# A change to a kernel

A Trainium2 kernel in Tile for eight cores. Each change is traced through the code before it is run; then its result is given, and at the end why.

## The inputs

From the reference program:

~~~python
kernel_name = 'mk_seq_postln_d1_jaxref_r8_99d7b2'
~~~

The reference program's inputs, by name, type and shape, before any split over the cores:

~~~text
L0_attn_x: bfloat16 [32, 256, 128]
L0_attn_qkv_w: bfloat16 [384, 128]
L0_attn_qkv_b: bfloat16 [384]
L0_attn_proj_w: bfloat16 [128, 128]
L0_attn_proj_b: bfloat16 [128]
L0_ffn_ln1_w: bfloat16 [128]
L0_ffn_c_attn_w: bfloat16 [128, 384]
L0_ffn_c_proj_w: bfloat16 [128, 128]
L0_ffn_ln2_w: bfloat16 [128]
L0_ffn_router_w: bfloat16 [128, 8]
L0_ffn_w1: bfloat16 [128, 2048]
L0_ffn_w2: bfloat16 [2048, 128]
~~~

## The kernel

This version passes the check below. Lines that stand in the diff are not repeated here, as marked.

~~~python
import math
import numpy as np
import ml_dtypes
from concourse import mybir
import concourse.bass as bass
BF = mybir.dt.bfloat16
F16 = mybir.dt.float16
F32 = mybir.dt.float32
U32 = mybir.dt.uint32
ALU = mybir.AluOpType
ACTF = mybir.ActivationFunctionType
AX = mybir.AxisListType
NB = 4
SC = 1.0 / math.sqrt(8.0)
EPS = 1e-5
def input_shard_spec():
    return {"L0_attn_x": (("core_a", "core_b", "hbm"), None, None)}
def _consts():
    bf = ml_dtypes.bfloat16
    c = {}
    perm = np.zeros((128, 256), np.float32)
    perm[:, :128] = np.eye(128)
    for i in range(64):
        perm[2 * i + 1, 128 + 2 * i] = -1.0
        perm[2 * i, 128 + 2 * i + 1] = 1.0
    pos = np.arange(256, dtype=np.float64)
    inv = 1.0 / 10000.0 ** (np.arange(0, 8, 2) / 8.0)
    ang = pos[:, None] * inv[None, :]
    cos = np.repeat(np.cos(ang), 2, axis=1)
    sin = np.repeat(np.sin(ang), 2, axis=1)
    cs = np.stack([cos[:, ::1], sin[:, ::1]], 1).reshape(2, 128, 16).transpose(1, 0, 2).reshape(128, 32)
    r = np.arange(128)
    mk = np.zeros((128, 6), np.float32)
    for j in range(2):
        mk[:, j] = (r // 16) % 2 == j
    for j in range(4):
        mk[:, 2 + j] = (r // 8) % 4 == j
    hm = np.zeros((128, 8, 8), np.float32)
    for h in range(8):
        hm[h * 16 : h * 16 + 8, h, :] = 1.0
    iota = np.tile(np.arange(8, dtype=np.float32), (128, 1))
    c["cf"] = np.concatenate([cs, mk, hm.reshape(128, 64), iota], 1).astype(np.float32)
    tri = (r[None, :] >= r[:, None]).astype(np.float32)
    pool = np.zeros((128, 8), np.float32)
    pool[r, r % 8] = 1.0
    ones0 = np.zeros((128, 128), np.float32)
    ones0[0] = 1.0
    c["cb"] = np.concatenate([np.eye(128, dtype=np.float32), perm, ones0], 1).astype(bf)
    c["cb2"] = np.concatenate([np.tile(tri, (1, 4)), pool], 1).astype(bf)
    il = np.zeros((128, 2, 2, 128), np.float16)
    for t in range(2):
        for s in range(2):
            for p in range(128):
                q = 2 * p + s - 128 * t
                if 0 <= q < 128:
                    il[q, t, s, p] = 1.0
    c["ch"] = np.concatenate([np.eye(128, dtype=np.float16), il.reshape(128, 512)], 1)
    return c
def kernel(tc, ins, outs):
    nc = tc.nc
    out = outs[0]
    ins = {k: v[tuple(slice(None) for _ in v.shape)] for k, v in ins.items()}
    x = ins["L0_attn_x"]
    cst = {k: nc.inline_tensor(v, name="c_" + k) for k, v in _consts().items()}
    V, S, G, T, SY = nc.vector, nc.scalar, nc.gpsimd, nc.tensor, nc.sync
# ... lines 66 to 77 stand in the diff
            eng.dma_start(out=t[:], in_=ap)
            return t
        xs = pp.tile([128, 8, 128], BF, name="xs")
        xr = x.rearrange("b (t p) c -> p b t c", p=128)
        xsv = xs[:].rearrange("p (b t) c -> p b t c", t=2)
        SY.dma_start(out=xsv[:, 0], in_=xr[:, 0])
        cb = load("cb", cst["cb"][:, :], [128, 512], BF, S)
        qkvw = cp.tile([128, 3, 128], BF, name="qkvw")
        SY.dma_start(out=qkvw[:], in_=ins["L0_attn_qkv_w"].rearrange("(k p) c -> p k c", p=128))
        braw = cp.tile([1, 512], BF, name="braw")
        qkvb = ins["L0_attn_qkv_b"]
        S.dma_start(out=braw[:, 0:384], in_=qkvb.unsqueeze(0))
        cf = load("cf", cst["cf"][:, :], [128, 110], F32, S)
        ch = load("ch", cst["ch"][:, :], [128, 640], F16)
        cb2 = load("cb2", cst["cb2"][:, :], [128, 520], BF)
        SY.dma_start(out=xsv[:, 1:4], in_=xr[:, 1:4])
        ident, perm, ones0 = cb[:, 0:128], cb[:, 128:384], cb[:, 384:512]
        ident16, ilv = ch[:, 0:128], ch[:, 128:640].rearrange("p (t s q) -> p t s q", t=2, s=2)
        csv, mk, hm, iota8 = cf[:, 0:32].rearrange("p (t k d) -> p t k d", t=2, k=2), cf[:, 32:38], cf[:, 38:102], cf[:, 102:110]
        tri, pool8 = cb2[:, 0:512], cb2[:, 512:520]
        bvcol = cp.tile([128, 1], BF, name="bvcol")
        SY.dma_start(out=bvcol[:], in_=qkvb[256:384].unsqueeze(1))
        pw = cp.tile([128, 128], BF, name="pw")
        SY.dma_start(out=pw[:], in_=ins["L0_attn_proj_w"][:, :])
        pbraw = cp.tile([1, 128], BF, name="pbraw")
        SY.dma_start(out=pbraw[:], in_=ins["L0_attn_proj_b"].unsqueeze(0))
        lnw = cp.tile([128, 2], BF, name="lnw")
        SY.dma_start(out=lnw[:, 0:1], in_=ins["L0_ffn_ln1_w"].unsqueeze(1))
        SY.dma_start(out=lnw[:, 1:2], in_=ins["L0_ffn_ln2_w"].unsqueeze(1))
        caw = cp.tile([128, 384], BF, name="caw")
        SY.dma_start(out=caw[:], in_=ins["L0_ffn_c_attn_w"][:, :])
        cpw = cp.tile([128, 128], BF, name="cpw")
        SY.dma_start(out=cpw[:], in_=ins["L0_ffn_c_proj_w"][:, :])
        rtw = cp.tile([128, 8], BF, name="rtw")
        SY.dma_start(out=rtw[:], in_=ins["L0_ffn_router_w"][:, :])
        w1 = cp.tile([128, 2048], BF, name="w1")
        SY.dma_start(out=w1[:], in_=ins["L0_ffn_w1"][:, :])
        w2 = cp.tile([128, 16, 128], BF, name="w2")
        SY.dma_start(out=w2[:], in_=ins["L0_ffn_w2"].rearrange("(k p) c -> p k c", p=128))
        lnwf = cp.tile([128, 2], F32, name="lnwf")
        mhalf = cp.tile([128, 2], F32, name="mhalf")
        econ = cp.tile([128, 2], F32, name="econ")
        caws = cp.tile([128, 384], F16, name="caws")
        w1s = cp.tile([128, 2048], F16, name="w1s")
        rtws = cp.tile([128, 8], F16, name="rtws")
# ... lines 123 to 398 stand in the diff
                T.matmul(ps[:, k, :], lhsT=caws[:, 128 * k : 128 * k + 128], rhs=xf, start=True, stop=True)
            qk2 = wp.tile([128, 2, 256], F16, name="qk2")
# ... lines 401 to 575 stand in the diff
~~~

## The check

Each version is built for the chip and then run in the instruction-level simulator with its race detector on. The run must end, and the outputs must be finite and agree with the reference within bounds. A version can fail by a data race, a semaphore race, a deadlock, NaN or inf, wrong values, a read of memory that it has not written, or a refusal by the build. The simulator fills memory that was never written with NaN and refuses most reads of bytes that still belong to an earlier tile. Tile gives a tile its slot at its first write; tiles of one tag take their slots in the order in which the code first writes them, while other ready work may be reordered; a deadlock over slots is found when the kernel is built.

## Change 1, to the kernel above

~~~diff
--- before.py
+++ after.py
@@ -66,12 +66,13 @@
     with (
         tc.sbuf_pool(name="const", bufs=1) as cp,
         tc.sbuf_pool(name="pers", bufs=1) as pp,
-        tc.sbuf_pool(name="work", bufs=2) as wp,
+        tc.sbuf_pool(name="work", bufs=3) as wp,
         tc.sbuf_pool(name="ptile", bufs=6) as ptp,
         tc.sbuf_pool(name="hpool", bufs=6) as hp,
         tc.psum_pool(name="psS", bufs=2) as psS,
         tc.psum_pool(name="psA", bufs=1) as psA,
-        tc.psum_pool(name="psM", bufs=3) as psM,
+        tc.psum_pool(name="psM", bufs=2) as psM,
+        tc.psum_pool(name="psZ", bufs=1) as psZ,
     ):
         def load(name, ap, shape, dt, eng=SY):
             t = cp.tile(shape, dt, name=name)
@@ -123,276 +124,301 @@
         sh1 = cp.tile([128, 1], F32, name="sh1")
         sh2 = cp.tile([128, 1], F32, name="sh2")
         brow = cp.tile([128, 512], BF, name="brow")
-        G.memset(brow[:], 0.0)
-        qka, kwa, cna, kq1, kq2, va = [], [], [], [], [], []
-        def setup(i):
-            eng = V if i == 0 else G
-            if i < 2:
-                t = pp.tile([128, 2, 32, 16], F16, name=f"qka{i}")
-                eng.memset(t[:], 0.0)
-                eng.memset(t[:, :, 16:32, 8:9], 1.0)
-                qka.append(t)
-                for lst, nm in ((kwa, "kwa"), (cna, "cna")):
-                    t = pp.tile([128, 2, 16, 16], F16, name=f"{nm}{i}")
-                    G.memset(t[:], 0.0)
-                    lst.append(t)
-            if i < 3:
-                t = pp.tile([128, 2, 4, 256], F16, name=f"kq1{i}")
-                (V if i == 0 else G).memset(t[:], 0.0)
-                kq1.append(t)
-        def setup2(i):
-            t = pp.tile([128, 4, 256], F16, name=f"kq2{i}")
-            G.memset(t[:], 0.0)
-            kq2.append(t)
+        va = []
         for i in range(8):
             t = pp.tile([128, 2, 16, 9], F16, name=f"va{i}")
             va.append(t)
         rl_all = pp.tile([128, 8, 32], F32, name="rl_all")
         xT = pp.tile([128, 8, 128], BF, name="xT")
-        def x_transpose(b):
-            pt = psM.tile([128, 2, 128], BF, name="m")
-            for t in range(2):
-                T.transpose(pt[:, t, :], xs[:, 2 * b + t, :], ident)
-            V.tensor_copy(out=xT[:, 2 * b : 2 * b + 2, :], in_=pt[:])
-        setup(0)
-        V.tensor_copy(out=brow[0:1, 0:256], in_=braw[:, 0:256])
-        V.tensor_scalar(out=brow[0:1, 256:512:2], in0=braw[:, 1:256:2], scalar1=-1.0, scalar2=None, op0=ALU.mult)
-        V.tensor_copy(out=brow[0:1, 257:512:2], in_=braw[:, 0:256:2])
-        x_transpose(0)
         wcat = cp.tile([128, 512], BF, name="wcat")
         wv = cp.tile([128, 128], BF, name="wv")
-        pt = psM.tile([128, 512], F32, name="m")
-        for k in range(2):
-            T.matmul(pt[:, 256 * k : 256 * k + 256], lhsT=qkvw[:, k, :], rhs=perm, start=True, stop=True)
-        for k in range(2):
-            (V.tensor_copy if k == 0 else S.copy)(
-                out=wcat[:].rearrange("p (s k c) -> p k s c", s=2, k=2)[:, k],
-                in_=pt[:].rearrange("p (k s c) -> p k s c", s=2, k=2)[:, k],
-            )
         pwT = cp.tile([128, 128], F16, name="pwT")
         prow = cp.tile([128, 128], F16, name="prow")
-        def prep_wv():
-            pt = psM.tile([128, 128], BF, name="m")
-            T.transpose(pt[:], qkvw[:, 2, :], ident)
-            V.tensor_copy(out=wv[:], in_=pt[:])
-        def prep_late():
-            G.memset(mhalf[:], -0.5)
-            G.memset(econ[:], math.e)
-            G.memset(sh2[:], -20.0)
-            G.memset(prow[:], 0.0)
-            pt = psM.tile([128, 128], BF, name="m")
-            T.transpose(pt[:], pw[:], ident)
-            V.tensor_copy(out=pwT[:], in_=pt[:])
-            pt = psM.tile([1, 128], F32, name="m")
-            T.matmul(pt[:], lhsT=bvcol[:], rhs=pwT[:], start=True, stop=True)
-            V.tensor_tensor(out=prow[0:1, :], in0=pt[:], in1=pbraw[:], op=ALU.add)
-            G.tensor_copy(out=lnwf[:], in_=lnw[:])
-            G.tensor_scalar(out=caws[:], in0=caw[:], scalar1=lnwf[:, 0:1], scalar2=1.0, op0=ALU.mult, op1=ALU.mult)
-        def prep_moe():
-            G.tensor_scalar(out=rtws[:], in0=rtw[:], scalar1=lnwf[:, 1:2], scalar2=1.0, op0=ALU.mult, op1=ALU.mult)
-            for k in range(4):
-                G.tensor_scalar(out=w1s[:, 512 * k : 512 * k + 512], in0=w1[:, 512 * k : 512 * k + 512],
-                                scalar1=lnwf[:, 1:2], scalar2=1.0, op0=ALU.mult, op1=ALU.mult)
-        x1s, xn1T, z2s, xn2T, gates = {}, {}, {}, {}, {}
-        qms, vas = {}, {}
+        qka = [pp.tile([128, 2, 32, 16], F16, name=f"qka{i}") for i in range(2)]
+        kwa = [pp.tile([128, 2, 16, 16], F16, name=f"kwa{i}") for i in range(2)]
+        cna = [pp.tile([128, 2, 16, 16], F16, name=f"cna{i}") for i in range(2)]
+        kq1 = [pp.tile([128, 2, 4, 256], F16, name=f"kq1{i}") for i in range(3)]
+        kq2 = [pp.tile([128, 4, 256], F16, name=f"kq2{i}") for i in range(4)]
+        qms = [pp.tile([128, 2, 2, 256], F16, name=f"qm{i}") for i in range(3)]
+        qm2s = [pp.tile([128, 4, 256], F16, name=f"qm2{i}") for i in range(3)]
+        x1s = [pp.tile([128, 2, 128], F16, name=f"x1{i}") for i in range(4)]
+        xn1T = [pp.tile([128, 2, 128], F16, name=f"xn1T{i}") for i in range(4)]
+        xn2T = [pp.tile([128, 2, 128], F16, name=f"xn2T{i}") for i in range(4)]
+        z2s = [pp.tile([128, 2, 128], F16, name=f"z2{i}") for i in range(4)]
+        gates = [pp.tile([128, 8, 2], F32, name=f"gt{i}") for i in range(4)]
+        fins = [pp.tile([128, 2, 128], BF, name=f"fin{i}") for i in range(4)]
+        everys = [pp.tile([128, 8, 256], BF, name=f"every{i}") for i in range(4)]
+        avs, zps = {}, {}
+        def qka_init(i, eng):
+            eng.memset(qka[i][:], 0.0)
+            eng.memset(qka[i][:, :, 16:32, 8:9], 1.0)
         def rstd(dst, var, n):
             e = wp.tile([128, n], F32, name="rse")
             G.tensor_scalar(out=e[:], in0=var, scalar1=EPS, scalar2=1.0, op0=ALU.add, op1=ALU.mult)
             G.tensor_tensor(out=dst, in0=e[:], in1=mhalf[:, 0:n], op=ALU.pow)
+        def prep_late():
+            G.memset(prow[:], 0.0)
+            G.tensor_copy(out=lnwf[:], in_=lnw[:])
+            pt = psM.tile([128, 128], BF, name="m")
+            T.transpose(pt[:], pw[:], ident)
+            V.tensor_copy(out=pwT[:], in_=pt[:])
+            yield
+            pt = psM.tile([1, 128], F32, name="m")
+            T.matmul(pt[:], lhsT=bvcol[:], rhs=pwT[:], start=True, stop=True)
+            V.tensor_tensor(out=prow[0:1, :], in0=pt[:], in1=pbraw[:], op=ALU.add)
+            G.tensor_scalar(out=caws[:], in0=caw[:], scalar1=lnwf[:, 0:1], scalar2=1.0, op0=ALU.mult, op1=ALU.mult)
+            yield
+        def prep_moe():
+            G.tensor_scalar(out=rtws[:], in0=rtw[:], scalar1=lnwf[:, 1:2], scalar2=1.0, op0=ALU.mult, op1=ALU.mult)
+            for k in range(8):
+                G.tensor_scalar(out=w1s[:, 256 * k : 256 * k + 256], in0=w1[:, 256 * k : 256 * k + 256],
+                                scalar1=lnwf[:, 1:2], scalar2=1.0, op0=ALU.mult, op1=ALU.mult)
+                yield
+        def zero(eng, *aps):
+            for ap in aps:
+                eng.memset(ap, 0.0)
+                yield
         def stageA1(b):
-            pb = b % 2
-            if b > 0:
-                x_transpose(b)
-            qk = qka[pb]
+            qk, kw, cn, kq, vb = qka[b % 2], kwa[b % 2], cna[b % 2], kq1[b % 3], va[b]
             E = V if b == 0 else G
-            kq, vb = kq1[b % 3], va[b]
-            G.memset(vb[:, :, :, 8:9], 1.0)
+            copy = S.copy if b < 2 else V.tensor_copy
+            pt = psM.tile([128, 2, 128], BF, name="m")
+            for t in range(2):
+                T.transpose(pt[:, t, :], xs[:, 2 * b + t, :], ident)
+            V.tensor_copy(out=xT[:, 2 * b : 2 * b + 2, :], in_=pt[:])
+            if b == 0:
+                pt = psM.tile([128, 512], F32, name="m")
+                for k in range(2):
+                    T.matmul(pt[:, 256 * k : 256 * k + 256], lhsT=qkvw[:, k, :], rhs=perm, start=True, stop=True)
+                for k in range(2):
+                    (V.tensor_copy if k == 0 else S.copy)(
+                        out=wcat[:].rearrange("p (s k c) -> p k s c", s=2, k=2)[:, k],
+                        in_=pt[:].rearrange("p (k s c) -> p k s c", s=2, k=2)[:, k],
+                    )
+            yield
             for t in range(2):
                 ps = psM.tile([128, 512], F32, name="m")
                 T.matmul(ps[:], lhsT=xT[:, 2 * b + t, :], rhs=wcat[:], start=True, stop=False)
                 T.matmul(ps[:], lhsT=ones0, rhs=brow[:], start=False, stop=True)
-                t1 = wp.tile([128, 256], F32, name="t1")
-                t2 = wp.tile([128, 256], F32, name="t2")
-                V.tensor_tensor(out=t1[:].rearrange("p (h d) -> p h d", d=8), in0=ps[:, 0:256].rearrange("p (h d) -> p h d", d=8), in1=csv[:, t, 0, :].unsqueeze(1).to_broadcast([128, 32, 8]), op=ALU.mult)
-                V.tensor_tensor(out=t2[:].rearrange("p (h d) -> p h d", d=8), in0=ps[:, 256:512].rearrange("p (h d) -> p h d", d=8), in1=csv[:, t, 1, :].unsqueeze(1).to_broadcast([128, 32, 8]), op=ALU.mult)
-                E.tensor_tensor(
-                    out=qk[:, t, :, 0:8],
-                    in0=t1[:].rearrange("p (h d) -> p h d", d=8),
-                    in1=t2[:].rearrange("p (h d) -> p h d", d=8),
-                    op=ALU.add,
-                )
-            yield
+                t1 = wp.tile([128, 32, 8], F32, name="t1")
+                t2 = wp.tile([128, 32, 8], F32, name="t2")
+                for k, tk in enumerate((t1, t2)):
+                    V.tensor_tensor(
+                        out=tk[:], in0=ps[:, 256 * k : 256 * k + 256].rearrange("p (h d) -> p h d", d=8),
+                        in1=csv[:, t, k, :].unsqueeze(1).to_broadcast([128, 32, 8]), op=ALU.mult)
+                E.tensor_tensor(out=qk[:, t, :, 0:8], in0=t1[:], in1=t2[:], op=ALU.add)
+                if b > 0:
+                    yield
+            if b == 0:
+                pt = psZ.tile([128, 128], BF, name="z")
+                T.transpose(pt[:], qkvw[:, 2, :], ident)
+                S.copy(out=wv[:], in_=pt[:])
+            kk = qk[:, :, 16:32, 0:8]
+            sq = wp.tile([128, 2, 16, 8], F32, name="sq")
+            E.tensor_tensor(out=sq[:], in0=kk, in1=kk, op=ALU.mult)
+            if b > 0:
+                yield
             ps = psM.tile([128, 4, 256], F16, name="m")
             for t in range(2):
                 for k in range(4):
                     T.transpose(
                         ps[:, k, 128 * t : 128 * t + 128],
-                        qk[:, t, 8 * k : 8 * k + 8, :].rearrange("p h e -> p (h e)"),
-                        ident16,
-                    )
+                        qk[:, t, 8 * k : 8 * k + 8, :].rearrange("p h e -> p (h e)"), ident16)
             qkT = wp.tile([128, 4, 256], F16, name="qkT")
-            V.tensor_copy(out=qkT[:], in_=ps[:])
-            yield
-            sq = wp.tile([128, 2, 128], F32, name="sq")
-            kk = qk[:, :, 16:32, 0:8]
-            E.tensor_tensor(out=sq[:].rearrange("p t (h d) -> p t h d", d=8), in0=kk, in1=kk, op=ALU.mult)
+            copy(out=qkT[:], in_=ps[:])
             n1 = wp.tile([128, 32], F32, name="n1")
-            V.tensor_reduce(out=n1[:], in_=sq[:].rearrange("p t (h d) -> p (t h) d", d=8), axis=AX.X, op=ALU.add)
             n2 = wp.tile([128, 32], F32, name="n2")
+            n3 = wp.tile([128, 32], F32, name="n3")
+            V.tensor_reduce(out=n1[:], in_=sq[:].rearrange("p t h d -> p (t h) d"), axis=AX.X, op=ALU.add)
             V.tensor_tensor(out=n2[:], in0=n1[:], in1=n1[:], op=ALU.mult)
-            n3 = wp.tile([128, 32], F32, name="n3")
             V.tensor_scalar(out=n3[:], in0=n2[:], scalar1=40000.0, scalar2=None, op0=ALU.add)
             V.reciprocal(out=n3[:], in_=n3[:])
             V.tensor_tensor(out=n2[:], in0=n2[:], in1=n3[:], op=ALU.mult)
             for t in range(2):
                 E.tensor_tensor(
-                    out=kwa[pb][:, t, :, 0:8],
-                    in0=qk[:, t, 16:32, 0:8],
-                    in1=n2[:, 16 * t : 16 * t + 16].unsqueeze(2).to_broadcast([128, 16, 8]),
-                    op=ALU.mult,
-                )
-            yield
+                    out=kw[:, t, :, 0:8], in0=qk[:, t, 16:32, 0:8],
+                    in1=n2[:, 16 * t : 16 * t + 16].unsqueeze(2).to_broadcast([128, 16, 8]), op=ALU.mult)
+            for g in range(4):
+                (S.copy if b == 0 else G.tensor_copy)(
+                    out=kq[32 * g : 32 * g + 32, :, g, :], in_=qkT[32 * g : 32 * g + 32, 2:4, :])
+            yield
+            if b > 0:
+                yield
             ps = psM.tile([128, 2, 8], F32, name="m")
             for u in range(2):
                 for t in range(2):
-                    T.matmul(
-                        ps[:, u, :],
-                        lhsT=kwa[pb][:, t, 8 * u : 8 * u + 8, :].rearrange("p h e -> p (h e)"),
-                        rhs=pool8, start=(t == 0), stop=(t == 1),
-                    )
+                    T.matmul(ps[:, u, :], lhsT=kw[:, t, 8 * u : 8 * u + 8, :].rearrange("p h e -> p (h e)"),
+                             rhs=pool8, start=(t == 0), stop=(t == 1))
             kg = wp.tile([128, 2, 8, 8], F16, name="kg")
             for u in range(2):
                 V.tensor_tensor(
-                    out=kg[:, u, :, :],
-                    in0=ps[:, u, :].unsqueeze(1).to_broadcast([128, 8, 8]),
-                    in1=hm.rearrange("p (h g) -> p h g", g=8),
-                    op=ALU.mult,
-                )
-            for g in range(4):
-                E.tensor_copy(out=kq[32 * g : 32 * g + 32, :, g, :], in_=qkT[32 * g : 32 * g + 32, 2:4, :])
-            yield
+                    out=kg[:, u, :, :], in0=ps[:, u, :].unsqueeze(1).to_broadcast([128, 8, 8]),
+                    in1=hm.rearrange("p (h g) -> p h g", g=8), op=ALU.mult)
+            if b > 0:
+                yield
             ps = psM.tile([128, 2, 2, 64], F32, name="m")
             for t in range(2):
                 for u in range(2):
-                    T.matmul(
-                        ps[:, t, u, :], lhsT=qkT[:, u, 128 * t : 128 * t + 128],
-                        rhs=kg[:, u, :, :].rearrange("p h g -> p (h g)"), start=True, stop=True,
-                    )
+                    T.matmul(ps[:, t, u, :], lhsT=qkT[:, u, 128 * t : 128 * t + 128],
+                             rhs=kg[:, u, :, :].rearrange("p h g -> p (h g)"), start=True, stop=True)
             V.tensor_reduce(
-                out=cna[pb][:, :, :, 8],
-                in_=ps[:].rearrange("p t u (h g) -> p t (u h) g", g=8),
-                axis=AX.X, op=ALU.max, negate=True,
-            )
-            yield
-            ps = psM.tile([128, 2, 128], F32, name="m")
-            for t in range(2):
-                T.matmul(ps[:, t, :], lhsT=xT[:, 2 * b + t, :], rhs=wv[:], start=True, stop=True)
-            V.tensor_copy(out=vb[:, :, :, 0:8], in_=ps[:].rearrange("p t (h d) -> p t h d", d=8))
-            yield
+                out=cn[:, :, :, 8], in_=ps[:].rearrange("p t u (h g) -> p t (u h) g", g=8),
+                axis=AX.X, op=ALU.max, negate=True)
+            if b > 0:
+                yield
             ps = psM.tile([128, 2, 256], F16, name="m")
             for t in range(2):
                 for u in range(2):
-                    T.transpose(
-                        ps[:, u, 128 * t : 128 * t + 128],
-                        cna[pb][:, t, 8 * u : 8 * u + 8, :].rearrange("p h e -> p (h e)"),
-                        ident16,
-                    )
+                    T.transpose(ps[:, u, 128 * t : 128 * t + 128],
+                                cn[:, t, 8 * u : 8 * u + 8, :].rearrange("p h e -> p (h e)"), ident16)
             qc = wp.tile([128, 2, 256], F16, name="qc")
             V.tensor_tensor(out=qc[:], in0=ps[:], in1=qkT[:, 0:2, :], op=ALU.add)
-            qm = wp.tile([128, 2, 2, 256], F16, name="qm")
             for j in range(2):
-                V.tensor_scalar(out=qm[:, :, j, :], in0=qc[:], scalar1=mk[:, j : j + 1], scalar2=None, op0=ALU.mult)
-            qms[b] = qm
-        def stageB1(b):
-            pb = b % 2
-            av = psA.tile([128, 2, 16, 9], F32, name="av")
-            avs[b] = av
-            qm = qms[b]
-            for u in range(2):
-                for g in range(4):
-                    s = psS.tile([128, 2, 512], F32, name="s")
-                    for kb in range(2):
-                        T.matmul(
-                            s[:, kb, :], lhsT=kq1[b % 3][:, u, g, 128 * kb : 128 * kb + 128],
-                            rhs=qm[:, u, :, :].rearrange("p j q -> p (j q)"), start=True, stop=True,
-                        )
-                    p = ptp.tile([128, 2, 2, 256], BF, name="p")
-                    S.activation(
-                        out=p[:].rearrange("p k j q -> p (k j q)"), in_=s[:].rearrange("p k q -> p (k q)"),
-                        func=ACTF.Exp, bias=sh1[:, 0:1], scale=SC,
-                    )
-                    for j in range(2):
-                        h = 8 * u + 2 * g + j
-                        for qb in range(2):
-                            for kb in range(2):
-                                T.matmul(
-                                    av[:, qb, h, :], lhsT=p[:, kb, j, 128 * qb : 128 * qb + 128],
-                                    rhs=va[b][:, kb, h, :], start=(kb == 0), stop=(kb == 1),
-                                )
-                    yield
-        def attn_norm(av, slot):
+                V.tensor_scalar(out=qms[b % 3][:, :, j, :], in0=qc[:], scalar1=mk[:, j : j + 1], scalar2=None, op0=ALU.mult)
+            ps = psM.tile([128, 2, 128], F32, name="m")
+            for t in range(2):
+                T.matmul(ps[:, t, :], lhsT=xT[:, 2 * b + t, :], rhs=wv[:], start=True, stop=True)
+            copy(out=vb[:, :, :, 0:8], in_=ps[:].rearrange("p t (h d) -> p t h d", d=8))
+            yield
+        def newav(b):
+            avs[b] = psA.tile([128, 2, 16, 9], F32, name="av")
+        def iterB1(b, i):
+            u, g = i // 4, i % 4
+            s = psS.tile([128, 2, 512], F32, name="s")
+            for kb in range(2):
+                T.matmul(s[:, kb, :], lhsT=kq1[b % 3][:, u, g, 128 * kb : 128 * kb + 128],
+                         rhs=qms[b % 3][:, u, :, :].rearrange("p j q -> p (j q)"), start=True, stop=True)
+            p = ptp.tile([128, 2, 2, 256], BF, name="p")
+            S.activation(out=p[:].rearrange("p k j q -> p (k j q)"), in_=s[:].rearrange("p k q -> p (k q)"),
+                         func=ACTF.Exp, bias=sh1[:, 0:1], scale=SC)
+            def later():
+                if i == 0:
+                    newav(b)
+                av = avs[b]
+                for j in range(2):
+                    h = 8 * u + 2 * g + j
+                    for qb in range(2):
+                        for kb in range(2):
+                            T.matmul(av[:, qb, h, :], lhsT=p[:, kb, j, 128 * qb : 128 * qb + 128],
+                                     rhs=va[b][:, kb, h, :], start=(kb == 0), stop=(kb == 1))
+            return later
+        def iterB2(b, i):
+            g, jp = i // 2, i % 2
+            vv, kq = va[4 + b], kq2[b]
+            s = psS.tile([128, 1024], F32, name="s")
+            q2 = qm2s[b % 3][:, 2 * jp : 2 * jp + 2, :]
+            T.matmul(s[:, 0:512].rearrange("p (t j q) -> p t j q", t=2, j=2), lhsT=kq[:, g, 0:128],
+                     rhs=q2.rearrange("p j (t q) -> p t j q", t=2), start=True, stop=True)
+            T.matmul(s[:, 512:768].rearrange("p (j q) -> p j q", j=2), lhsT=kq[:, g, 128:256],
+                     rhs=q2[:, :, 128:256], start=True, stop=True)
+            p = ptp.tile([128, 3, 2, 128], BF, name="p")
+            S.activation(out=p[:].rearrange("p a j q -> p (a j q)"), in_=s[:, 0:768], func=ACTF.Exp, bias=sh2[:, 0:1], scale=SC)
+            if jp == 0:
+                V.tensor_tensor(
+                    out=p[:, 0:3:2, :, :].rearrange("p a j q -> p a (j q)"),
+                    in0=p[:, 0:3:2, :, :].rearrange("p a j q -> p a (j q)"),
+                    in1=tri.rearrange("p (a f) -> p a f", a=2), op=ALU.mult)
+            else:
+                for a in (0, 2):
+                    G.affine_select(
+                        out=p[:, a, :, :], in_=p[:, a, :, :], pattern=[[0, 2], [1, 128]],
+                        compare_op=ALU.is_ge, fill=0.0, base=0, channel_multiplier=-1)
+            def later():
+                if i == 0:
+                    newav(4 + b)
+                av = avs[4 + b]
+                for j in range(2):
+                    h = 4 * g + 2 * jp + j
+                    T.matmul(av[:, 0, h, :], lhsT=p[:, 0, j, :], rhs=vv[:, 0, h, :], start=True, stop=True)
+                    T.matmul(av[:, 1, h, :], lhsT=p[:, 1, j, :], rhs=vv[:, 0, h, :], start=True, stop=False)
+                    T.matmul(av[:, 1, h, :], lhsT=p[:, 2, j, :], rhs=vv[:, 1, h, :], start=False, stop=True)
+            return later
+        def iterD(b, q):
+            xf = xn2T[b][:].rearrange("p t q -> p (t q)")
+            s = psS.tile([128, 4, 256], F32, name="s")
+            for f in range(4):
+                T.matmul(s[:, f, :], lhsT=w1s[:, 128 * (4 * q + f) : 128 * (4 * q + f) + 128], rhs=xf, start=True, stop=True)
+            h = hp.tile([128, 4, 256], F16, name="h")
+            S.activation(out=h[:].rearrange("p f q -> p (f q)"), in_=s[:].rearrange("p f q -> p (f q)"), func=ACTF.Gelu)
+            pr = hp.tile([128, 2, 2, 128], F16, name="pr")
+            def later():
+                ps = psM.tile([128, 2, 2, 128], F32, name="m")
+                for e in range(2):
+                    for t in range(2):
+                        for f in range(2):
+                            T.matmul(ps[:, e, t, :], lhsT=h[:, 2 * e + f, t:256:2],
+                                     rhs=w2[:, 4 * q + 2 * e + f, :], start=(f == 0), stop=(f == 1))
+                V.tensor_tensor(out=pr[:], in0=ps[:],
+                                in1=gates[b][:, 2 * q : 2 * q + 2, :].unsqueeze(3).to_broadcast([128, 2, 2, 128]), op=ALU.mult)
+            def last():
+                if q == 0:
+                    z = psZ.tile([128, 2, 128], F32, name="z") if b % 2 == 1 else psA.tile([128, 2, 128], F32, name="av")
+                    zps[b] = z
+                    for s2 in range(2):
+                        for t in range(2):
+                            T.matmul(z[:, s2, :], lhsT=ilv[:, t, s2, :], rhs=z2s[b][:, t, :], start=(t == 0 and s2 == 0), stop=False)
+                z = zps[b]
+                for e in range(2):
+                    T.matmul(z[:].rearrange("p t c -> p (t c)"), lhsT=ident16, rhs=pr[:, e].rearrange("p t c -> p (t c)"),
+                             start=False, stop=(q == 3 and e == 1))
+            return later, last
+        def attn_norm(av, slot, yT):
             rl = rl_all[:, slot, :].rearrange("p (t h) -> p t h", t=2)
             V.reciprocal(out=rl, in_=av[:, :, :, 8])
             y = wp.tile([128, 2, 128], F16, name="y")
-            for t in range(2):
-                V.tensor_tensor(
-                    out=y[:, t, :].rearrange("p (h d) -> p h d", d=8), in0=av[:, t, :, 0:8],
-                    in1=rl[:, t, :].unsqueeze(2).to_broadcast([128, 16, 8]), op=ALU.mult,
-                )
+            V.tensor_tensor(
+                out=y[:].rearrange("p t (h d) -> p (t h) d", d=8),
+                in0=av[:].rearrange("p t h d -> p (t h) d")[:, :, 0:8],
+                in1=rl_all[:, slot, :].unsqueeze(2).to_broadcast([128, 32, 8]), op=ALU.mult)
+            yield
             ps = psM.tile([128, 2, 128], F16, name="m")
             for t in range(2):
                 T.transpose(ps[:, t, :], y[:, t, :], ident16)
-            yT = wp.tile([128, 2, 128], F16, name="yT")
             V.tensor_copy(out=yT[:], in_=ps[:])
-            return yT
+            yield
         def stats(src):
             st = wp.tile([128, 2, 6], F32, name="st")
             mv = wp.tile([128, 2, 2], F32, name="mv")
             for t in range(2):
                 V.bn_stats(out=st[:, t, :], in_=src[:, t, :])
+            for t in range(2):
                 V.bn_aggr(out=mv[:, t, :], in_=st[:, t, :])
             r = wp.tile([128, 2], F32, name="r")
             rstd(r[:], mv[:, :, 1], 2)
             return mv, r
-        def norm(dst, src, mv, r, eng=None):
-            for t in range(2):
-                (eng or V).tensor_scalar(
-                    out=dst[:, t, :], in0=src[:, t, :], scalar1=mv[:, t, 0:1], scalar2=r[:, t : t + 1],
-                    op0=ALU.subtract, op1=ALU.mult,
-                )
+        def norm(dst, src, mv, r):
+            for t in range(2):
+                V.tensor_scalar(out=dst[:, t, :], in0=src[:, t, :], scalar1=mv[:, t, 0:1], scalar2=r[:, t : t + 1],
+                                op0=ALU.subtract, op1=ALU.mult)
         def stageC1(b):
-            yT = attn_norm(avs[b], 2 * b)
-            yield
-            z = psM.tile([128, 2, 128], F32, name="m")
+            yT = wp.tile([128, 2, 128], F16, name="yT")
+            yield from attn_norm(avs[b], 2 * b, yT)
+            z = psZ.tile([128, 2, 128], F32, name="z")
             for t in range(2):
                 T.matmul(z[:, t, :], lhsT=yT[:, t, :], rhs=pwT[:], start=True, stop=False)
                 T.matmul(z[:, t, :], lhsT=ident, rhs=xs[:, 2 * b + t, :], start=False, stop=False)
                 T.matmul(z[:, t, :], lhsT=ones0, rhs=prow[:], start=False, stop=True)
             mv, r = stats(z)
-            x1 = wp.tile([128, 2, 128], F16, name="x1", bufs=4)
-            norm(x1, z, mv, r)
-            x1s[b] = x1
-            yield
             v2 = wp.tile([128, 2], F32, name="v2")
             G.tensor_tensor(out=v2[:], in0=r[:], in1=r[:], op=ALU.mult)
             G.tensor_tensor(out=v2[:], in0=v2[:], in1=mv[:, :, 1], op=ALU.mult)
             r2 = wp.tile([128, 2], F32, name="r2")
             rstd(r2[:], v2[:], 2)
+            yield
+            yield
+            x1 = x1s[b]
+            norm(x1, z, mv, r)
             xn = wp.tile([128, 2, 128], F16, name="xn")
-            for t in range(2):
-                G.tensor_scalar(out=xn[:, t, :], in0=x1[:, t, :], scalar1=r2[:, t : t + 1], scalar2=1.0, op0=ALU.mult, op1=ALU.mult)
+            yield
+            for t in range(2):
+                V.tensor_scalar(out=xn[:, t, :], in0=x1[:, t, :], scalar1=r2[:, t : t + 1], scalar2=None, op0=ALU.mult)
+            yield
             ps = psM.tile([128, 2, 128], F16, name="m")
             for t in range(2):
                 T.transpose(ps[:, t, :], xn[:, t, :], ident16)
-            xt = wp.tile([128, 2, 128], F16, name="xn1T")
+            xt = xn1T[b]
             V.tensor_copy(out=xt[:], in_=ps[:])
-            xn1T[b] = xt
-        qm2s = {}
-        def stageA2(b):
-            pb = b % 2
-            xt = xn1T[b]
-            setup2(b)
-            G.memset(va[4 + b][:, :, :, 8:9], 1.0)
+            yield
             xf = xt[:].rearrange("p t q -> p (t q)")
             ps = psM.tile([128, 2, 256], F32, name="m")
             for k in range(2):
@@ -401,175 +427,139 @@
             V.tensor_copy(out=qk2[:], in_=ps[:])
             for g in range(4):
                 G.tensor_copy(out=kq2[b][32 * g : 32 * g + 32, g, :], in_=qk2[32 * g : 32 * g + 32, 1, :])
-            qm2 = wp.tile([128, 4, 256], F16, name="qm2")
             for j in range(4):
-                V.tensor_scalar(out=qm2[:, j, :], in0=qk2[:, 0, :], scalar1=mk[:, 2 + j : 3 + j], scalar2=None, op0=ALU.mult)
-            qm2s[b] = qm2
+                V.tensor_scalar(out=qm2s[b % 3][:, j, :], in0=qk2[:, 0, :], scalar1=mk[:, 2 + j : 3 + j], scalar2=None, op0=ALU.mult)
             yield
             ps = psM.tile([128, 2, 128], F32, name="m")
             for t in range(2):
                 T.matmul(ps[:, t, :], lhsT=xt[:, t, :], rhs=caws[:, 256:384], start=True, stop=True)
             V.tensor_copy(out=va[4 + b][:, :, :, 0:8], in_=ps[:].rearrange("p t (h d) -> p t h d", d=8))
-        def stageB2(b):
-            pb = b % 2
-            av = psA.tile([128, 2, 16, 9], F32, name="av")
-            avs[b] = av
-            qm = qm2s[b]
-            vv = va[4 + b]
-            for g in range(4):
-                for jp in range(2):
-                    s = psS.tile([128, 1024], F32, name="s")
-                    k0 = kq2[b][:, g, 0:128]
-                    k1 = kq2[b][:, g, 128:256]
-                    q2 = qm[:, 2 * jp : 2 * jp + 2, :]
-                    T.matmul(s[:, 0:512].rearrange("p (t j q) -> p t j q", t=2, j=2), lhsT=k0,
-                             rhs=q2.rearrange("p j (t q) -> p t j q", t=2), start=True, stop=True)
-                    T.matmul(s[:, 512:768].rearrange("p (j q) -> p j q", j=2), lhsT=k1,
-                             rhs=q2[:, :, 128:256], start=True, stop=True)
-                    p = ptp.tile([128, 3, 2, 128], BF, name="p")
-                    S.activation(out=p[:].rearrange("p a j q -> p (a j q)"), in_=s[:, 0:768], func=ACTF.Exp, bias=sh2[:, 0:1], scale=SC)
-                    if jp == 0:
-                        V.tensor_tensor(
-                            out=p[:, 0:3:2, :, :].rearrange("p a j q -> p a (j q)"),
-                            in0=p[:, 0:3:2, :, :].rearrange("p a j q -> p a (j q)"),
-                            in1=tri.rearrange("p (a f) -> p a f", a=2), op=ALU.mult)
-                    else:
-                        for a in (0, 2):
-                            G.affine_select(
-                                out=p[:, a, :, :], in_=p[:, a, :, :], pattern=[[0, 2], [1, 128]],
-                                compare_op=ALU.is_ge, fill=0.0, base=0, channel_multiplier=-1)
-                    for j in range(2):
-                        h = 4 * g + 2 * jp + j
-                        T.matmul(av[:, 0, h, :], lhsT=p[:, 0, j, :], rhs=vv[:, 0, h, :], start=True, stop=True)
-                        T.matmul(av[:, 1, h, :], lhsT=p[:, 1, j, :], rhs=vv[:, 0, h, :], start=True, stop=False)
-                        T.matmul(av[:, 1, h, :], lhsT=p[:, 2, j, :], rhs=vv[:, 1, h, :], start=False, stop=True)
-                    yield
+            yield
         def stageC2(b):
-            yT = attn_norm(avs[b], 2 * b + 1)
-            yield
-            z = psM.tile([128, 2, 128], F32, name="m")
+            yT = wp.tile([128, 2, 128], F16, name="yT")
+            yield from attn_norm(avs[4 + b], 2 * b + 1, yT)
+            z = psZ.tile([128, 2, 128], F32, name="z")
             for t in range(2):
                 T.matmul(z[:, t, :], lhsT=yT[:, t, :], rhs=cpw[:], start=True, stop=False)
                 T.matmul(z[:, t, :], lhsT=ident16, rhs=x1s[b][:, t, :], start=False, stop=True)
             mv, r = stats(z)
-            z2 = wp.tile([128, 2, 128], F16, name="z2", bufs=4)
-            V.tensor_tensor(out=z2[:], in0=z[:], in1=x1s[b][:], op=ALU.add)
-            z2s[b] = z2
+            V.tensor_tensor(out=z2s[b][:], in0=z[:], in1=x1s[b][:], op=ALU.add)
+            yield
             yield
             xn = wp.tile([128, 2, 128], F16, name="xn")
             norm(xn, z, mv, r)
+            yield
             ps = psM.tile([128, 2, 128], F16, name="m")
             for t in range(2):
                 T.transpose(ps[:, t, :], xn[:, t, :], ident16)
-            xt = wp.tile([128, 2, 128], F16, name="xn2T", bufs=4)
+            xt = xn2T[b]
             V.tensor_copy(out=xt[:], in_=ps[:])
-            xn2T[b] = xt
+            yield
             ps = psM.tile([128, 2, 8], F32, name="m")
             for t in range(2):
                 T.matmul(ps[:, t, :], lhsT=xt[:].rearrange("p t q -> p (t q)")[:, t:256:2], rhs=rtws[:], start=True, stop=True)
-            yield
             lg = wp.tile([128, 2, 8], F32, name="lg")
             V.tensor_copy(out=lg[:], in_=ps[:])
             mx = wp.tile([128, 2, 8], F32, name="mx")
             ix = wp.tile([128, 2, 8], U32, name="ix")
             for t in range(2):
                 V.max(out=mx[:, t, :], in_=lg[:, t, :])
+            d = wp.tile([128, 2], F32, name="gd")
+            V.tensor_tensor(out=d[:], in0=mx[:, :, 1], in1=mx[:, :, 0], op=ALU.subtract)
+            e2 = wp.tile([128, 2], F32, name="ge")
+            G.tensor_tensor(out=e2[:], in0=econ[:], in1=d[:], op=ALU.pow)
+            for t in range(2):
                 V.max_index(out=ix[:, t, :], in_max=mx[:, t, :], in_values=lg[:, t, :])
             ixf = wp.tile([128, 2, 2], F32, name="ixf")
             V.tensor_copy(out=ixf[:], in_=ix[:, :, 0:2])
-            d = wp.tile([128, 2], F32, name="gd")
-            V.tensor_tensor(out=d[:], in0=mx[:, :, 1], in1=mx[:, :, 0], op=ALU.subtract)
+            yield
             g = wp.tile([128, 2, 2], F32, name="gg")
-            e2 = wp.tile([128, 2], F32, name="ge")
-            G.tensor_tensor(out=e2[:], in0=econ[:], in1=d[:], op=ALU.pow)
             g1 = wp.tile([128, 2], F32, name="g1")
             V.tensor_scalar(out=g1[:], in0=e2[:], scalar1=1.0, scalar2=None, op0=ALU.add)
             V.reciprocal(out=g[:, :, 0], in_=g1[:])
             V.tensor_tensor(out=g[:, :, 1], in0=e2[:], in1=g[:, :, 0], op=ALU.mult)
-            gt = wp.tile([128, 8, 2], F32, name="gt", bufs=4)
+            gt = gates[b]
             gb = wp.tile([128, 8, 2], F32, name="gb")
             for t in range(2):
                 G.tensor_scalar(out=gt[:, :, t], in0=iota8, scalar1=ixf[:, t, 0:1], scalar2=g[:, t, 0:1], op0=ALU.is_equal, op1=ALU.mult)
                 G.tensor_scalar(out=gb[:, :, t], in0=iota8, scalar1=ixf[:, t, 1:2], scalar2=g[:, t, 1:2], op0=ALU.is_equal, op1=ALU.mult)
             G.tensor_tensor(out=gt[:], in0=gt[:], in1=gb[:], op=ALU.add)
-            gates[b] = gt
-        fins, everys = {}, {}
-        def stageD(b):
-            xf = xn2T[b][:].rearrange("p t q -> p (t q)")
-            gt = gates[b]
-            z = psA.tile([128, 2, 128], F32, name="av")
-            for s2 in range(2):
-                for t in range(2):
-                    T.matmul(z[:, s2, :], lhsT=ilv[:, t, s2, :], rhs=z2s[b][:, t, :], start=(t == 0 and s2 == 0), stop=False)
-            for q in range(4):
-                s = psS.tile([128, 4, 256], F32, name="s")
-                for f in range(4):
-                    T.matmul(s[:, f, :], lhsT=w1s[:, 128 * (4 * q + f) : 128 * (4 * q + f) + 128], rhs=xf, start=True, stop=True)
-                h = hp.tile([128, 4, 256], F16, name="h")
-                S.activation(out=h[:].rearrange("p f q -> p (f q)"), in_=s[:].rearrange("p f q -> p (f q)"), func=ACTF.Gelu)
-                ps = psM.tile([128, 2, 2, 128], F32, name="m")
-                for e in range(2):
-                    for t in range(2):
-                        for f in range(2):
-                            T.matmul(ps[:, e, t, :], lhsT=h[:, 2 * e + f, t:256:2],
-                                     rhs=w2[:, 4 * q + 2 * e + f, :], start=(f == 0), stop=(f == 1))
-                pr = hp.tile([128, 2, 2, 128], F16, name="pr")
-                V.tensor_tensor(out=pr[:], in0=ps[:],
-                                in1=gt[:, 2 * q : 2 * q + 2, :].unsqueeze(3).to_broadcast([128, 2, 2, 128]), op=ALU.mult)
-                for e in range(2):
-                    T.matmul(z[:].rearrange("p t c -> p (t c)"), lhsT=ident16, rhs=pr[:, e].rearrange("p t c -> p (t c)"),
-                             start=False, stop=(q == 3 and e == 1))
-                yield
-            fins[b] = z
+            yield
         def stageE(b):
-            z = fins[b]
-            mv, r = stats(z)
-            fin = pp.tile([128, 2, 128], BF, name=f"fin{b}")
-            norm(fin, z, mv, r)
-            yield
-            every = pp.tile([128, 8, 256], BF, name=f"every{b}")
+            mv, r = stats(zps[b])
+            yield
+            yield
+            norm(fins[b], zps[b], mv, r)
+            yield
+            send(b)
+            yield
+        def send(b):
+            every, fin = everys[b], fins[b]
             with tc.collective(replica_groups=[list(range(8))], shared_outs=[every[:]], sems=1) as cc:
                 (recv,) = cc.sems
                 cc.remote_dma_broadcast_einops(
                     every[:], fin[:].rearrange("p t c -> p (t c)"), remote_sem=recv, repeat="R p f -> S p R f")
                 cc.wait_inc(recv, 16, acquire=[every[:]])
+        def store(b):
             ov = out[:, :, :].rearrange("(r b) (p t) c -> b p r (t c)", b=NB, t=2)
-            SY.dma_start(out=ov[b, :, 0:4], in_=every[:, 0:4])
-            S.dma_start(out=ov[b, :, 4:8], in_=every[:, 4:8])
-        G.memset(sh1[:], -25.0)
-        avs = {}
-        def fn(f, *a):
-            f(*a)
-            return
-            yield
-        def drive(main, *bg):
-            import itertools
-            bgs = [list_pieces for list_pieces in bg]
-            chain = itertools.chain(*bgs)
-            more = True
-            for _ in main:
-                for _k in range(2):
-                    if more:
-                        try:
-                            next(chain)
-                        except StopIteration:
-                            more = False
-            for _ in chain:
-                pass
-        setup(1)
-        drive(stageA1(0), fn(prep_wv), stageA1(1))
-        setup(2)
-        drive(stageB1(0), stageA1(2), fn(prep_late))
-        drive(stageB1(1), stageC1(0), stageA1(3), fn(prep_moe))
-        drive(stageB1(2), stageC1(1), stageA2(0))
-        drive(stageB1(3), stageC1(2), stageA2(1))
-        drive(stageB2(0), stageC1(3), stageA2(2))
-        drive(stageB2(1), stageC2(0), stageA2(3))
-        drive(stageB2(2), stageC2(1))
-        drive(stageB2(3), stageC2(2))
-        drive(stageD(0), stageC2(3))
-        drive(stageD(1), stageE(0))
-        drive(stageD(2), stageE(1))
-        drive(stageD(3), stageE(2))
-        for _ in stageE(3):
-            pass
+            SY.dma_start(out=ov[b, :, 0:4], in_=everys[b][:, 0:4])
+            SY.dma_start(out=ov[b, :, 4:8], in_=everys[b][:, 4:8])
+        ET = mybir.EngineType
+        with tc.manual_schedule(engines={ET.PE, ET.Activation, ET.DVE, ET.Pool}):
+            G.memset(brow[:], 0.0)
+            qka_init(0, V)
+            G.memset(kwa[0][:], 0.0)
+            G.memset(cna[0][:], 0.0)
+            V.memset(kq1[0][:], 0.0)
+            G.memset(sh1[:], -25.0)
+            G.memset(sh2[:], -20.0)
+            G.memset(mhalf[:], -0.5)
+            G.memset(econ[:], math.e)
+            for i in range(4):
+                G.memset(va[i][:, :, :, 8:9], 1.0)
+            S.copy(out=brow[0:1, 0:256], in_=braw[:, 0:256])
+            S.mul(out=brow[0:1, 256:512:2], in_=braw[:, 1:256:2], mul=-1.0)
+            S.copy(out=brow[0:1, 257:512:2], in_=braw[:, 0:256:2])
+            qka_init(1, G)
+            G.memset(kwa[1][:], 0.0)
+            G.memset(cna[1][:], 0.0)
+            a0, a1 = stageA1(0), stageA1(1)
+            next(a0)
+            next(a0)
+            G.memset(kq1[1][:], 0.0)
+            for _ in a0:
+                next(a1, None)
+            stream = [("B1", b, i) for b in range(4) for i in range(8)]
+            stream += [("B2", b, i) for b in range(4) for i in range(8)]
+            stream += [("D", b, i) for b in range(4) for i in range(4)]
+            starts = {0: [a1, zero(G, kq1[2][:]), prep_late()], 1: [stageA1(2)], 6: [prep_moe()], 9: [stageA1(3)],
+                      14: [zero(G, *(kq2[i][:] for i in range(4)))]}
+            for b in range(4):
+                starts.setdefault(8 * b + 10, []).append(stageC1(b))
+                starts.setdefault(42 + 8 * b, []).append(stageC2(b))
+                starts.setdefault(64 + 4 * b + 7, []).append(stageE(b))
+            for i in range(4, 8):
+                G.memset(va[i][:, :, :, 8:9], 1.0)
+            due, active = {}, []
+            it = 0
+            while it < len(stream) or active or any(k >= it for k in due) or any(k >= it for k in starts):
+                if it < len(stream):
+                    kind, b, i = stream[it]
+                    if kind == "D":
+                        l1, l2 = iterD(b, i)
+                        due.setdefault(it + 2, []).append(l1)
+                        due.setdefault(it + 3, []).append(l2)
+                    else:
+                        l = (iterB1 if kind == "B1" else iterB2)(b, i)
+                        due.setdefault(it + (3 if i == 0 else 2), []).append(l)
+                for f in due.pop(it, []):
+                    f()
+                active += starts.pop(it, [])
+                for g in list(active):
+                    try:
+                        next(g)
+                    except StopIteration:
+                        active.remove(g)
+                it += 1
+        for b in range(NB):
+            store(b)
~~~

### Trace

1. The hunks, in order.
 - Pools: `work` goes to 3 buffers, `psM` drops from 3 to 2, and `psZ` (1 buffer) is new.
 - Setup: `setup`, `setup2`, `x_transpose`, `prep_wv` go. `qka`, `kwa`, `cna`, `kq1`, `kq2`, `qms`, `qm2s`, `x1s`, `xn1T`, `xn2T`, `z2s`, `gates`, `fins`, `everys` become named tiles of `pp`.
 - `stageA1` is resliced and also builds `wcat` and `wv` for b = 0. `stageB1/B2/D` become `iterB1/iterB2/iterD`, which return deferred closures.
 - `attn_norm` becomes a generator. `stageA2` is folded into `stageC1`. `stageC1/C2/E` get more yields.
 - `send` and `store` are split, and the driver is a loop over `it` inside `tc.manual_schedule` for PE, Activation, DVE and Pool.

2. PSUM space. The `s` tile is 1024 fp32 = 4 KiB = 2 banks, times 2 = 4. `av` is 288 × 4 = 1152 bytes, 1 bank. `m` takes 2, `z` 1. The sum is 8, and the Trainium skill's PSUM page gives 8 banks per partition. No matmul output crosses a bank: `s[:, 0:512]`, `s[:, 512:768]`, and 256-column slices in `iterD`. It fits exactly.

3. SBUF. `const` is about 23 KiB, `pers` about 77 KiB (`everys` 16, `kq1` 12, `kq2` 8), `work` about 10 KiB × 3, `ptile` 12, `hpool` 18. About 160 KiB stands against roughly 208 usable, far from the limit.

4. Can fixed program order deadlock over slots? Here it can only if a tile's last use is coded in or after the instruction that first writes the tile that takes its slot. Every `psM` tile is filled and drained between two yields, and each `s` is drained by the `S.activation` directly behind it. Two slots suffice for `m`.

5. `psA`, by hand. B1(b) runs at it 8b..8b+7. `later` for i = 0 is due at 8b+3, i = 1 also at 8b+3 but appended second, so `newav` precedes it. i = 7 is due at 8b+9. `stageC1(b)` starts at 8b+10, and its first slice holds both reads of `av` (`V.reciprocal` and the merged multiply). The next `newav` is at 8b+11. For B2 the last `later` is 41+8b, C2 starts 42+8b, and the next `newav` is 43+8b. At the end C2(3) reads at 66, while `last` of D(0) takes the slot at 64+3 = 67. One iteration of margin each time; the order holds.

6. `psZ`. C1(b): slices 1 and 2 are `attn_norm`, slice 3 writes z at 12+8b, slice 4 is empty, slice 5 (`norm`) reads at 14+8b. C2(b): z written at 44+8b, last read at 46+8b. C1(3) ends with z at 38 before C2(0) writes at 44. C2(3) reads at 70; D(1), q = 0, it 68, `last` due at 71. E(1) starts at 75, norm at 77; D(3) takes it at 76+3 = 79. For even b: E(0) starts 71, norm 73; D(2) takes `av` at 75; E(2) norm at 81. All disjoint.

7. Does D's accumulation survive spreading over iterations? The first matmul alone has start (`t == 0 and s2 == 0`); it clears the bank's bits, s2 = 1 finds them clear and overwrites, later ones add. The skill's PSUM page describes exactly this for disjoint columns. Nothing else owns that bank until E has read it.

8. A1 for b > 0 has nine working or empty slices: 1 transpose, 2–3 the two t, 4 `sq`, 5 `kq`, 6 empty, 7 `kg`, 8 `cna`, 9 `qms` and `va`. Before the stream, `for _ in a0` yields once, so `a1` has done slice 1. Slice 2 is at it 0, `kq1[1]` at it 3, `qms[1]` and `va[1]` at it 7. B1(1) reads them from it 8. A shift of one would have read unwritten bytes; the count gives it 7.

9. A1(2) starts at 1: `kq1[2]` is zeroed at it 0, filled at 5; `qms[2]` at 9; B1(2) begins at 16. A1(3) starts at 9: `qka[1]`, `kwa[1]`, `cna[1]` were last read at 3, 5 and 7 by `a1`. `kq1[0]` is overwritten at 13 and `qms[0]` at 17, while B1(0) issued its last score matmul at 7. B1(3) begins at 24. Reused padding stays zero because only the same positions are rewritten.

10. `kq2[i]` is zeroed at 14+i, and C1(i) fills it at 17+8i. For i = 0 that is 14 before 17. `qm2s[0]` is rewritten by C1(3) at 34+7 = 41; B2(0) last reads it at 39. B2(3) starts at 56, after C1(3) writes `va[7]` at 42.

11. Weights and constants. `lnwf` and `pwT` at it 0, `prow` and `caws` at it 1, first read by C1(0) at 12 and 17. `rtws` at 6, `w1s` slices at 6..13, D from 64. `sh1`, `sh2`, `mhalf`, `econ` are set before the loop. `wv` is copied in `a0`'s second slice, read in its third. Ones columns: `va[0..3]` before `a0`, `va[4..7]` before the loop. `brow` is zeroed on G, then row 0 filled by `S.copy` and `S.mul`; Tile sees the overlap and orders the engines.

12. D inputs: C2(3) writes `xn2T[3]` at 71, `gates[3]` at 73; D(3) reads from 76 and 78. `pr` is allocated at it but written at it+2 and read at it+3; at most two or three of six live. `p` has at most four of six live. In `work`, `qkT` lives from slice 5 to 9, two live at once for `a1` and A1(2), of three.

13. Operand legality. Pool touches only SBUF: `kk`, `t1`, `qkT`, `r`, `lg` derivatives. The VectorE adds with PSUM have one PSUM input (`z` with `x1s`, `ps` with `qkT`, `pt` with `pbraw`). The merged view in `attn_norm` is [128, 32, 8] on all three operands, row stride 9 for `av`. `S.mul` takes a constant, reading `braw` in SBUF.

14. Collectives. `send(b)` at 74, 78, 82, 86 in the same order on all cores, and each core sends before `cc.wait_inc(recv, 16, ...)`. `fins[b]` is written one slice earlier. `store` reads `everys[b]` afterwards, with a RAW edge through the tile. How `manual_schedule` places the collective's own instructions is not printed; the printed lines show no cycle.

15. Forecast: no step found a fault. The riskiest new access is D(1)'s write of `psZ` at 71 behind C2(3)'s read, closed by that `norm` at 70; next is `qms[1]`, closed by the slice at it 7. The residue is the builder's handling of a collective under a manual schedule. A pass is expected.

Verdict before the run: it passes the check (chance of passing: 82 in 100).

### Result

The version passed the check.

## Why change 1 passed

A near version deadlocked:

~~~text
concourse.bass_interp.DeadlockException: Deadlock detected!
Tile z_1900 (needed by I-1901, InstMatmult from kernel.py::443) is waiting for a slot of tag 'z' (without tag= or offset=, a tile's tag is its name) of pool 'psZ' (bufs=1); all of that tag's slots are held by z_1859.
If the tiles on a line above must be live at the same time, raise bufs= for their tag or give some of them another tag.
Core 0, ins I-1902, InstMatmult from kernel.py::444 deadlocked waiting for instruction I-1901, InstMatmult from kernel.py::443 to start in instruction I-1902
[cut]
~~~

From that version to this one:

~~~diff
--- before.py
+++ after.py
@@ -353,5 +353,5 @@
             def last():
                 if q == 0:
-                    z = psZ.tile([128, 2, 128], F32, name="z") if b % 2 == 0 else psA.tile([128, 2, 128], F32, name="av")
+                    z = psZ.tile([128, 2, 128], F32, name="z") if b % 2 == 1 else psA.tile([128, 2, 128], F32, name="av")
                     zps[b] = z
                     for s2 in range(2):
~~~

The deciding place is the single `psZ` slot where the second attention layer hands over to stage D. C2(3) starts at 66, first writes its `z` at 68 and last reads it in `norm` at 70. D(0)'s `last` first runs at 67, D(1)'s at 71. The line that keeps this right is `psZ.tile(...) if b % 2 == 1 else psA.tile(...)`: D(0) takes the `av` slot, whose last reads are in C2(3)'s first slice at 66, and D(1) takes `z` at 71, after 70.

The near version has `b % 2 == 0`. There D(0) takes `z` at 67 and holds it until E(0)'s `norm` at 73. C2(3) needs the same slot at 68, and in the manual order the releasing instructions stand behind its matmul. The message says this of tag `z`, `psZ` (bufs=1): z_1900 waits for a slot held by z_1859. The message does not name the stages, but by the line numbers of the diffs its lines 443 and 444 are `stageC2`'s two matmuls into `z`. By the counts above C2(3) is the only C2 that meets a slot still held, and the holder is D(0).

The rule comes from the message and the code's fixed order: a one-slot tag must be last used before the next tile's first write wherever the releasing instructions would otherwise stand behind that write in the manual order. The later handovers also fit: E(0) reads at 73 before D(2) at 75, and E(1) at 77 before D(3) at 79. The deadlock was found at build, so that program never reached a chip; the pass says nothing about one.

The trace in hindsight. The forecast was right. Step 6 decided it, with step 5's sentence on C2(3) and D(0): C2(3)'s `z` spans 68 to 70, D(1) takes it at 71, and D(0) goes to `av` at 67. Recounted, these numbers hold, and the near version fails in exactly this handover.

Step 11 is false in "first read by C1(0) at 12 and 17" for two of the four names: `prep_late` itself reads `pwT` (as `rhs` of the `bvcol` matmul) and `lnwf` (as `scalar1` for `caws`) at it 1. Both are written at it 0, so the order still holds.

Step 1 is false in saying that all the listed names become named tiles of `pp`. The version before already had `qka`, `kwa`, `cna`, `kq1`, `kq2` and the `fin` and `every` tiles in `pp` under such names, and for these only the place of creation moved. The verdict does not rest on it.

Step 14 rested on unprinted builder behaviour, how a collective is placed under `manual_schedule`. Its doubt is settled by the pass for the simulator only.

To carry over. When a change fixes the issue order by hand and spreads a tile's use over iterations, list for each one-slot PSUM tag the iteration of first write and last read of every owner, and check the choice of pool at each handover between stages.
